# A change to a kernel

A Trainium2 kernel in raw Bass. Each change is traced through the code before it is run; then its result is given, and at the end why.

## The inputs

From the reference program:

~~~python
kernel_name = 'mk_seq_postln_d1_jaxref_r4_6f3937'
_drawn_inputs = setup_inputs
def setup_inputs(seed: int=0):
    np.random.seed(seed)
    _w = jnp.asarray
    def _L0_attn_setup():
        import jax, jax.numpy as jnp
        import numpy as np
        D_MODEL = 256
        N_HEADS = 16
        D_HIDDEN = 1024
        BATCH = 2
        N_CTX = 512
        def _split_heads(t, n_heads):
            B, S, D = t.shape
            return t.reshape(B, S, n_heads, D // n_heads).transpose(0, 2, 1, 3)
        key = jax.random.key(seed)
        ks = jax.random.split(key, 4)
        scale = 0.02
        x = jax.random.normal(ks[0], (BATCH, N_CTX, D_MODEL), dtype=jnp.float32)
        Wk = jax.random.normal(ks[1], (D_MODEL, D_MODEL), dtype=jnp.float32) * scale
        bk = jnp.zeros((D_MODEL,), dtype=jnp.float32)
        Wv = jax.random.normal(ks[2], (D_MODEL, D_HIDDEN), dtype=jnp.float32) * scale
        bv = jnp.zeros((D_HIDDEN,), dtype=jnp.float32)
        Wf = jax.random.normal(ks[3], (D_HIDDEN, D_MODEL), dtype=jnp.float32) * scale
        bf = jnp.zeros((D_MODEL,), dtype=jnp.float32)
        return {'x': x, 'Wk': Wk, 'bk': bk, 'Wv': Wv, 'bv': bv, 'Wf': Wf, 'bf': bf}
    _L0_attn_in = _L0_attn_setup()
    def _L0_ffn_setup():
        import jax, jax.numpy as jnp
        import numpy as np
        DIM = 256
        HIDDEN = 768
        SCALE = 1.0 / 127.0
        def _dequant(w_int, dtype):
            return w_int.astype(dtype) * jnp.asarray(SCALE, dtype)
        key = jax.random.key(seed)
        k_x, k_g, k_u, k_d = jax.random.split(key, 4)
        x = jax.random.normal(k_x, (4, 512, DIM), dtype=jnp.float32)
        w_gate = jax.random.randint(k_g, (HIDDEN, DIM), -127, 128, dtype=jnp.int32)
        w_up = jax.random.randint(k_u, (HIDDEN, DIM), -127, 128, dtype=jnp.int32)
        w_down = jax.random.randint(k_d, (DIM, HIDDEN), -127, 128, dtype=jnp.int32)
        return {'x': x, 'w_gate': w_gate, 'w_up': w_up, 'w_down': w_down}
    _L0_ffn_in = _L0_ffn_setup()
    _d = {'L0_attn_x': _L0_attn_in['x'], 'L0_attn_Wk': _L0_attn_in['Wk'], 'L0_attn_bk': _L0_attn_in['bk'], 'L0_attn_Wv': _L0_attn_in['Wv'], 'L0_attn_bv': _L0_attn_in['bv'], 'L0_attn_Wf': _L0_attn_in['Wf'], 'L0_attn_bf': _L0_attn_in['bf'], 'L0_ffn_w_gate': _L0_ffn_in['w_gate'], 'L0_ffn_w_up': _L0_ffn_in['w_up'], 'L0_ffn_w_down': _L0_ffn_in['w_down']}
    _x0 = _d['L0_attn_x']
    _d['L0_attn_x'] = jax.random.normal(jax.random.fold_in(jax.random.key(seed), 1), (8, 1024, 256), dtype=_x0.dtype)
    del _x0
    return _d
def setup_inputs(seed=0):
    import zlib
    import numpy as np
    out = dict(_drawn_inputs(seed))
    spreads = {'L0_attn_bk': (0.0, 0.8), 'L0_attn_bv': (0.0, 0.372), 'L0_attn_bf': (0.0, 0.1)}
    factors = {'L0_attn_Wk': 5.078, 'L0_attn_Wv': 4.415}
    for name, (base, spread) in spreads.items():
        noise = np.random.default_rng([zlib.crc32(name.encode()), seed]).standard_normal(out[name].shape)
        drawn = base * np.exp(spread * noise) if base else spread * noise
        out[name] = jnp.asarray(drawn.astype(out[name].dtype))
    for name, factor in factors.items():
        out[name] = (out[name] * factor).astype(out[name].dtype)
    return out
~~~

## The kernel

This version passes the check below. Parts that the changes do not touch are left out, as marked.

~~~python
from contextlib import ExitStack
import concourse.bass as bass
from concourse import mybir
F32 = mybir.dt.float32
F32R = mybir.dt.float32r
BF16 = mybir.dt.bfloat16
F16 = mybir.dt.float16
I32 = mybir.dt.int32
ALU = mybir.AluOpType
ACT = mybir.ActivationFunctionType
AX = mybir.AxisListType
P = 128
BANK = 512
MASKED = -1.0e30
EPS = 1.0e-5
HSCALE = 0.125
SQ = 32
LN_EXP = "natural_log_exp_and_others"
QSCALE = 1.0 / 127.0
HSTEP = 64
SROWS = 48
SHROWS = 2
GT = tuple((0, u) for u in range(4)) + tuple((1, u) for u in range(8))
GS = ((0, 0), (4, 0), (5, 0), (2, 0), (6, 0), (7, 0), (1, 0), (4, 1), (5, 1), (3, 0), (6, 1), (7, 1))
NS = 12
NBURST = 8
RINGP = 3
LEAD = 2
PV_AT = (2, 2, 3, 4, 4, 5, 5, 6, 7, 8, 8, 9)
O0_AT = 5
O1_AT = 10
DEN_AT = 11
DEN_COPY_AT = 12
ALONE = 2
JOB_AT = (6, 7, 9)
YSCALE = 2048.0
def walk(eng, steps, first, unroll, rounds, body):
    for r in range(first):
        body(r, 0)
    with eng.Fori(0, rounds) as it:
        for k in range(unroll):
            body(first + k, it)
    for r in range(first + unroll * rounds, steps):
        body(r, 0)
def settle(eng, passed):
    eng.sem_inc(passed, 1)
def after(r, b, lag):
    return divmod(NBURST * r + b - lag, NBURST)
def build(nc, xT, x, Wk, bk, Wv, bv, Wf, bf, wg, wu, wd, out):
    B, D, S = xT.shape
    HV = Wv.shape[1]
    FH = wg.shape[1]
    DH = 16
    H = D // DH
    DV = HV // H
    DC = D // P
    HC = HV // P
    FC = FH // P
    NT = S // P
    PAIRS = B * H // 2
    U = BANK
    UT = U // P
    UNITS = B * S // U
    HPC = P // DH
    assert DH * 8 == P and DV * 2 == P and S == 2 * U and 3 * DH == SROWS and UT == 4
    qd = nc.dram_tensor("q_rows", (3, B, H, DH, S), F32, kind="Internal").ap()
    kd = nc.dram_tensor("k_rows", (3, B, H, DH, S), F32, kind="Internal").ap()
    vd = nc.dram_tensor("v_pairs", (PAIRS, NT, P, P), F32, kind="Internal").ap()
    od = nc.dram_tensor("o_heads", (B, HV, S), F32, kind="Internal").ap()
    sd = nc.dram_tensor("shifts", (PAIRS, 2, SHROWS, S), F32, kind="Internal").ap()
    dd = nc.dram_tensor("denominators", (PAIRS, 2, 2, BANK), F32, kind="Internal").ap()
    rd = nc.dram_tensor("reciprocals", (B, H, S), F32, kind="Internal").ap()
    with ExitStack() as ctx:
        def sb(name, shape, dt, c=ctx):
            return c.enter_context(nc.sbuf_tensor(name, shape, dt))
        def sem(name):
            return ctx.enter_context(nc.semaphore(name))
# ... lines 78 to 103 left out
        RING = 4
        qctx = ExitStack()
        Q = [sb(f"q_stack{i}", [HSTEP + SROWS + SHROWS, S], F32R, qctx) for i in range(RING)]
        qctx.close()
        dn = [dn0, sb("den_wide1", [P, HC, U], F32)]
        K = [sb(f"k_stack{i}", [HSTEP + SROWS + SHROWS, S], F32R) for i in range(RING)]
        V = [sb(f"v_pair{i}", [P, NT, P], F32) for i in range(RING)]
# ... lines 111 to 115 left out
        den_r = sb("den_reciprocal", [P, 8 * S // P], F32)
# ... lines 117 to 122 left out
        def q0_of(t):
            c, u = GT[t]
            return max(BANK * c, P * u)
        def width_of(t):
            return BANK * (GT[t][0] + 1) - q0_of(t)
        W = [sb(f"weights{t}", [P, 2, width_of(t)], F32, abctx) for t in range(NS)]
# ... lines 129 to 150 left out
        rg = [ctx.enter_context(nc.psum_tensor(f"ring{i}", [P, 2, BANK], F32)) for i in range(RINGP)]
        oo = [ctx.enter_context(nc.psum_tensor(f"o_acc{i}", [P, BANK], F32)) for i in range(2)]
# ... lines 153 to 162 left out
        s_wrest = sem("ffn_weights_ready")
        s_passed = {e: sem(f"passed_{e}") for e in ("sp", "act", "pool", "dve")}
# ... lines 165 to 182 left out
        s_st = sem("scoresT_ready")
        s_w = sem("weights_made")
# ... lines 185 to 190 left out
        s_dst = [sem(f"den_stored{i}") for i in range(2)]
        s_dcl = sem("den_compact_loaded")
        s_rec = sem("reciprocals_ready")
        s_rst = sem("reciprocals_stored")
        s_oev = sem("o_copied")
        s_ost = [sem(f"o_stored{i}") for i in range(2)]
# ... lines 197 to 223 left out
        JOBS = [("k", c, 0) for c in range(DC)] + [("v", i, hf) for i in range(UT) for hf in range(2)]
        NB = len(a_banks)
        NJ = len(JOBS)
        NV = NJ - DC
        SHARE = (range(0, 3), range(3, 5), range(5, 8), range(8, 10))
        GROUPS = PAIRS // 4
        def unit_beside(r, it):
            a = r // 4 + ALONE
            return a + it if a < UNITS else None
        def job_at(r, it, b):
            for back in range(2):
                if r - back >= 0 and b + NBURST * back in JOB_AT and unit_beside(r - back, it) is not None:
                    share = SHARE[(r - back) % 4]
                    i = JOB_AT.index(b + NBURST * back) - len(JOB_AT) + len(share)
                    if i >= 0:
                        return share[i], unit_beside(r - back, it)
            return None
        def job_ended(r, it, b):
            return job_at(r, it, b - 1) if b else job_at(r - 1, it, NBURST - 1)
        def bank_of(what, i):
            return rg[(2 * i + (what == "s")) % RINGP]
        def uses(b):
            return [("s" if p % 2 else "t", p // 2) for p in range(RINGP * b, RINGP * (b + 1))]
        def wait_job_copied(eng, a, j):
            if j < DC:
                eng.wait_ge(s_ks, DC * a + j + 1)
            else:
                eng.wait_ge(s_ev, NV * a + j - DC + 1)
        def is_diag(t):
            c, u = GT[t]
            return u >= 4 * c
        def masked(t):
            return sum(is_diag(i) for i in range(t + 1))
        NM = masked(NS - 1)
        ADDS = (1, 2, 3, 7, 8, 9, 10, 11)
        NA = len(ADDS)
        def added(t):
            return sum(i <= t for i in ADDS)
        STEPS_B = PAIRS + 5
        LOOP_B = (STEPS_B, 12, 4, UNITS - ALONE - 4)
        STEPS_C = UNITS + 1
        LOOP_C = (STEPS_C, 3, 2, (UNITS - 6) // 2)
        def unit_of(r, it):
            return r // 2 + it, (r % 2) * U
        @block.sync
        def _(sp):
            def load_x(a, first=False):
                if not first:
                    sp.wait_ge(s_xs, a)
                    settle(sp, s_passed["sp"])
                sp.dma_start(xt[:], xT[bass.ds(a // 2, 1), :, bass.ds(a % 2 * U, U)].rearrange(
                    "o (c p) t -> (o p) c t", p=P)).then_inc(s_xt, 16)
            def store_rows(rows, parts, stored, a):
                for m, split in enumerate(parts):
                    sp.dma_start(rows.rearrange("m b h d t -> m b (h d) t")[m, bass.ds(a // 2, 1), :,
                                                                           bass.ds(a % 2 * U, U)].rearrange(
                        "o (c p) t -> (o p) c t", p=P), split[:].bitcast(F32)).then_inc(stored, 16)
            def store_q(a):
                sp.wait_ge(s_xs, a + 1)
                settle(sp, s_passed["sp"])
                store_rows(qd, (x_hi, x_hi, x_lo), s_qst, a)
            def store_k(a):
                sp.wait_ge(s_ks, DC * (a + 1))
                settle(sp, s_passed["sp"])
                store_rows(kd, (k_hi, k_lo, k_hi), s_kst, a)
            def store_v(a, i):
                sp.wait_ge(s_ev, NV * a + 2 * (i + 1))
                settle(sp, s_passed["sp"])
                sp.dma_start(vd[bass.ds(a // 2 * HC, HC), bass.ds(a % 2 * UT + i, 1)].rearrange(
                    "h o t v -> (o t) h v"), vs[:, i].rearrange("t (h v) -> t h v", v=P)
                    ).then_inc(s_vst[i], 16)
            def load_stacks(r, it):
                n = r + RING * it
                slot = r % RING
                if r % 4 == 0:
                    for stored in (s_qst, s_kst):
                        sp.wait_ge(stored, 16 * 3 * (min(r // 4 + 2, UNITS) + it))
                        settle(sp, s_passed["sp"])
                if r >= RING:
                    sp.wait_ge(s_st, NS * (n - RING + 1))
                    settle(sp, s_passed["sp"])
                for stack, rows in ((Q, qd), (K, kd)):
                    for h in range(2):
                        sp.dma_start(stack[slot][HSTEP * h:HSTEP * h + SROWS, :].bitcast(F32),
                                     rows.rearrange("m b h d t -> m (b h) d t")[:, bass.ds(2 * n + h, 1)].rearrange(
                                         "m o d t -> (o d) m t")).then_inc(s_stack[slot], 16)
            def load_v(r, it):
                n = r + RING * it
                slot = r % RING
                if r % 4 == 0:
                    for stored in s_vst:
                        sp.wait_ge(stored, 16 * (min(r // 4 + 2, UNITS) + it))
                        settle(sp, s_passed["sp"])
                if r >= RING:
                    sp.wait_ge(s_pv, NS * (n - RING + 1))
                    settle(sp, s_passed["sp"])
                sp.dma_start(V[slot][:], vd[bass.ds(n, 1)].rearrange("o k t v -> (o t) k v")
                             ).then_inc(s_v[slot], 16)
            def store_o(r, n):
                sp.wait_ge(s_oev, 2 * (n + 1))
                settle(sp, s_passed["sp"])
                sp.dma_start(od.rearrange("b h t -> (b h) t")[bass.ds(n * P, P), :],
                             osb[r % 2][:]).then_inc(s_ost[r % 2], 16)
            def move_shifts(n):
                sp.wait_ge(s_shs, n + 1)
                settle(sp, s_passed["sp"])
                for i in range(P // SQ):
                    sp.dma_start(sd[bass.ds(n, 1)].rearrange("o h m (u s q) -> (o h m u) s q", s=P // SQ, q=SQ)[:, i],
                                  shiftT[SQ * i:SQ * (i + 1), :].bitcast(F32)).then_inc(s_shd, 16)
            def load_shifts(r, n):
                sp.wait_ge(s_shd, 16 * (P // SQ) * (n + 1))
                settle(sp, s_passed["sp"])
                for h in range(2):
                    row = HSTEP * h + SROWS
                    sp.dma_start(Q[r % RING][row:row + SHROWS, :].bitcast(F32),
                                  sd[bass.ds(n, 1), h].rearrange("o m t -> (o m) t")).then_inc(s_shl[r % RING], 16)
            def store_den(r, n):
                sp.wait_ge(s_dev, n + 1)
                settle(sp, s_passed["sp"])
                sp.dma_start(dd[bass.ds(n, 1)].rearrange("o h c t -> (o h c) t"),
                             den_sb[r % 2][0:P:SQ, :]).then_inc(s_dst[r % 2], 16)
            def load_den(i):
                for stored in s_dst:
                    sp.wait_ge(stored, 16 * 2 * (i + 1))
                    settle(sp, s_passed["sp"])
                sp.dma_start(den_c[:], dd[bass.ds(4 * i, 4)].rearrange("n h c (p f) -> (n h c p) f", f=8 * S // P)
                             ).then_inc(s_dcl, 16)
            def store_rec(i):
                sp.wait_ge(s_rec, i + 1)
                settle(sp, s_passed["sp"])
                sp.dma_start(rd.rearrange("b h (p f) -> (b h p) f", f=8 * S // P)[bass.ds(P * i, P), :],
                             den_r[:]).then_inc(s_rst, 16)
            def attend(r, it):
                n = r + RING * it
                a, k = unit_beside(r, it), r % 4
                if r + 1 < PAIRS:
                    load_stacks(r + 1, it)
                if k == 0 and r >= 4 and unit_beside(r - 4, it) is not None:
                    store_v(unit_beside(r - 4, it), 2)
                    store_v(unit_beside(r - 4, it), 3)
                if r < PAIRS:
                    load_v(r, it)
                if 1 <= r <= PAIRS:
                    move_shifts(n - 1)
                    load_shifts(r - 1, n - 1)
                if a is not None:
                    if k == 1:
                        store_k(a)
                    if k == 2:
                        store_v(a, 0)
                        if r // 4 + ALONE + 1 < UNITS:
                            load_x(a + 1)
                    if k == 3:
                        store_v(a, 1)
                if r % 4 == 3 and 7 <= r < 4 * GROUPS + 7:
                    load_den((r - 7) // 4 + it)
                if 3 <= r < PAIRS + 3:
                    store_o(r - 3, n - 3)
                    store_den(r - 3, n - 3)
                if r % 4 == 1 and 9 <= r < 4 * GROUPS + 9:
                    store_rec((r - 9) // 4 + it)
                if a is not None and k == 0:
                    store_q(a)
                if r == PAIRS - 6:
                    sp.wait_ge(s_job, NJ * UNITS)
                    sp.wait_ge(s_xs, UNITS)
                    sp.wait_ge(s_qst, 16 * 3 * UNITS)
                    sp.wait_ge(s_kst, 16 * 3 * UNITS)
                    for stored in s_vst:
                        sp.wait_ge(stored, 16 * UNITS)
                    for i in range(2):
                        sp.wait_ge(s_ost[i], 16 * (PAIRS // B // 2))
                    sp.wait_ge(s_rst, 16 * 2)
                    load_g(0, 0)
                if r == PAIRS - 4:
                    load_dn(0, 0)
                if r == PAIRS - 2:
                    load_g(1, 0)
                if r == PAIRS + LEAD:
                    sp.wait_ge(s_st, NS * PAIRS)
                    load_dn(1, 0)
            def load_g(r, it):
                b, t0 = unit_of(r, it)
                n = r + 2 * it
                if r >= 2:
                    sp.wait_ge(s_wf, UT * (n - 1))
                    settle(sp, s_passed["sp"])
                    sp.wait_ge(s_y, UT * (n - 1))
                    settle(sp, s_passed["sp"])
                sp.dma_start(g[r % 2][:], od[bass.ds(b, 1), :, t0:t0 + U].rearrange(
                    "o (c p) t -> (o p) c t", p=P)).then_inc(s_g[r % 2], 16)
                sp.dma_start(xn[r % 2][:], x[bass.ds(n * U, U), :].rearrange(
                    "(i p) d -> p i d", p=P)).then_inc(s_xn[r % 2], 16)
            def load_dn(r, it):
                b, t0 = unit_of(r, it)
                n = r + 2 * it
                if r >= 2:
                    sp.wait_ge(s_gn, HC * (n - 1))
                    settle(sp, s_passed["sp"])
                for h in range(2):
                    sp.dma_start(dn[r % 2][DV * h:DV * (h + 1)], rd[bass.ds(b, 1), h:H:2, t0:t0 + U].rearrange(
                        "o c t -> (o c) t").partition_broadcast(DV)).then_inc(s_dn[r % 2], 16)
# ... lines 426 to 433 left out
                load_x(a + 1)
                store_k(a)
                if a == 1:
                    sp.wait_ge(s_krows, 2 * RING)
                    load_stacks(0, 0)
                for i in range(UT):
                    store_v(a, i)
            sp.dma_start(wf_sb[:], Wf.rearrange("(c p) n -> p c n", p=P)).then_inc(s_w_in, 16)
            sp.dma_start(wi_in[0][:].rearrange("p (c n) -> p c n", c=DC),
                         wg.rearrange("(c p) n -> p c n", p=P)).then_inc(s_w_in, 16)
            sp.dma_start(wi_in[1][:].rearrange("p (c n) -> p c n", c=DC),
                         wu.rearrange("(c p) n -> p c n", p=P)).then_inc(s_w_in, 16)
            sp.dma_start(wi_in[2][:].rearrange("p (c n) -> p c n", c=FC),
                         wd.rearrange("(c p) n -> p c n", p=P)).then_inc(s_w_in, 16)
            walk(sp, *LOOP_B, attend)
            store_rec(GROUPS - 1)
            for i in range(2):
                sp.wait_ge(s_ost[i], 16 * PAIRS // 2)
            for i in range(2):
                sp.wait_ge(s_dst[i], 16 * PAIRS // 2)
            sp.wait_ge(s_rst, 16 * GROUPS)
            def finish(r, it):
                n = r + 2 * it
                if r + 2 < UNITS:
                    load_dn(r + 2, it)
                if r + 2 < UNITS:
                    load_g(r + 2, it)
                if r >= 1:
                    sp.wait_ge(s_zn, UT * n)
                    settle(sp, s_passed["sp"])
                    sp.dma_start(out[bass.ds((n - 1) * U, U), :].rearrange("(i p) d -> p i d", p=P),
                                 z[(r - 1) % 2][:]).then_inc(s_out[(r - 1) % 2], 16)
            walk(sp, *LOOP_C, finish)
            for i in range(2):
                sp.wait_ge(s_out[i], 16 * UNITS // 2)
        @block.gpsimd
        def _(pool):
            pool.memset(ident32[:], 0.0).then_inc(s_blank, 1)
            pool.memset(causal[:], 0.0).then_inc(s_blank, 1)
            pool.wait_ge(s_blank, 2)
            pool.affine_select(out=ident32[:], in_=ident32[:], compare_op=ALU.not_equal, fill=1.0, base=0,
                               pattern=[[-1, P]], channel_multiplier=1).then_inc(s_const, 1)
            last = causal[:, BANK - P:BANK]
# ... lines 477 to 485 left out
            def mask(t, rt, n):
                pool.wait_ge(s_w, NS * n + t + 1)
                settle(pool, s_passed["pool"])
                diag = W[t][:, :, 0:P]
                if t == 0:
                    if rt >= 2:
                        pool.wait_ge(s_den, n - 1)
                        settle(pool, s_passed["pool"])
                    pool.affine_select(out=acc0[rt % 2][:, :, 0:P], in_=diag, compare_op=ALU.is_ge, fill=0.0, base=0,
                                       pattern=[[0, 2], [1, P]], channel_multiplier=-1)
                pool.affine_select(out=diag, in_=diag, compare_op=ALU.is_ge, fill=0.0, base=0,
                                   pattern=[[0, 2], [1, P]], channel_multiplier=-1).then_inc(s_sel, 1)
            def add(t, rt, n):
# ... lines 499 to 504 left out
                else:
                    pool.wait_ge(s_w, NS * n + t + 1)
                if t == 7:
                    pool.wait_ge(s_add1, 2 * (n + 1))
# ... lines 509 to 511 left out
                pool.tensor_tensor(dst, other, W[t][:, :, :], ALU.add).then_inc(s_add, 1)
            def attend(r, it):
                n = r + RING * it
                for t in range(NS):
                    if LEAD <= r < PAIRS + LEAD:
                        if is_diag(t):
                            mask(t, r - LEAD, n - LEAD)
                        if t in (2, 3, 4) or t >= 8:
                            add(t - 1, r - LEAD, n - LEAD)
                    if t == 0 and LEAD < r <= PAIRS + LEAD:
                        add(NS - 1, r - LEAD - 1, n - LEAD - 1)
            walk(pool, *LOOP_B, attend)
            def finish(r, it):
                if r >= 1:
                    m = r - 1 + 2 * it
                    for f in range(FC):
                        pool.wait_ge(s_hh, FC * m + f + 1)
                        pool.tensor_tensor(h_lo[:, f], h32[f % 2][:], h_hi[:, f],
                                           ALU.subtract).then_inc(s_hl, 1)
            walk(pool, *LOOP_C, finish)
        @block.tensor
        def _(pe):
            def mm(o, l, r, start, stop):
                return nc.tensor.matmul(o, l, r, start=start, stop=stop)
            def job(j, a, bank, chunks=range(DC)):
                what, i, hf = JOBS[j]
# ... lines 538 to 562 left out
            pe.wait_ge(s_krows, 2 * RING)
            def job_beside(r, it, b):
                found = job_at(r, it, b)
                if found is None:
                    return
                i, a = found
                if i == 0:
                    pe.wait_ge(s_xs, a + 1)
                    wait_job_copied(pe, a - 1, NJ - 1)
                else:
                    wait_job_copied(pe, a, i - 1)
                if b in (6, 7) and r >= LEAD:
                    pe.wait_ge(s_oev, 2 * (r - LEAD + RING * it) + 1)
                job(i, a, oo[0][:])
            def score(j, r, n, it):
                q, k = Q[r % RING], K[r % RING]
                u, kc = GS[j]
                w = min(BANK, P * (u + 1) - BANK * kc)
                if j == 0:
                    pe.wait_ge(s_stack[r % RING], 16 * 4 * (r // RING + it + 1))
                if r >= LEAD and NS * (r - LEAD) + j > 0:
                    pe.wait_ge(s_w, NS * (n - LEAD) + j)
                elif NS * r + j > 1:
                    pe.wait_ge(s_max, NS * n + j - 1)
                for h in range(2):
                    rows = slice(HSTEP * h, HSTEP * h + SROWS)
                    e = mm(bank_of("s", j)[:, h, 0:w], q[rows, P * u:P * (u + 1)], k[rows, BANK * kc:BANK * kc + w],
                           True, True)
                e.then_inc(s_sc, 1)
            def scoreT(t, rt, n, it):
                q, k = Q[rt % RING], K[rt % RING]
                c, u = GT[t]
                if t == 0:
                    pe.wait_ge(s_shl[rt % RING], 16 * 2 * (rt // RING + it + 1))
                if rt + LEAD < PAIRS or (rt + LEAD == PAIRS and t < 2):
                    pe.wait_ge(s_max, NS * (n + LEAD) + t - 1)
                else:
                    pe.wait_ge(s_w, NS * n + t - 2)
                for h in range(2):
                    rows = slice(HSTEP * h, HSTEP * h + SROWS + SHROWS)
                    e = mm(bank_of("t", t)[:, h, 0:width_of(t)], k[rows, P * u:P * (u + 1)],
                           q[rows, q0_of(t):q0_of(t) + width_of(t)], True, True)
                e.then_inc(s_st, 1)
            def weigh(t, r, rp, n, it):
                c, u = GT[t]
                if t == 0:
                    pe.wait_ge(s_v[rp % RING], 16 * (rp // RING + it + 1))
                    found = job_at(r, it, JOB_AT[-1] - NBURST)
                    if found:
                        wait_job_copied(pe, found[1], found[0])
                    if rp >= 1:
                        pe.wait_ge(s_oev, 2 * (n - 1) + 1)
                if t == 4 and rp >= 1:
                    pe.wait_ge(s_dev, n)
                pe.wait_ge(s_w, NS * n + t + 1)
                if is_diag(t):
                    pe.wait_ge(s_sel, NM * n + masked(t))
                for h in range(2):
                    e = mm(oo[c][DV * h:DV * (h + 1), BANK - width_of(t):BANK],
                           V[rp % RING][:, u, DV * h:DV * (h + 1)], W[t][:, h, :], u == 0, u == 4 * c + 3)
                e.then_inc(s_pv, 1)
            def denominators(rn, n):
                pe.wait_ge(s_oev, 2 * (n + 1))
                pe.wait_ge(s_add, NA * (n + 1))
                for h in range(2):
                    for c in range(2):
                        row = SQ * (2 * h + c)
                        e = mm(oo[1][row:row + SQ, :], ones[:], (acc0[rn % 2] if c == 0 else acc1)[:, h, :], True, True)
                e.then_inc(s_den, 1)
            def attend(r, it):
                n = r + RING * it
                for b in range(NBURST):
                    for what, i in uses(b):
                        if what == "t" and LEAD <= r < PAIRS + LEAD:
                            scoreT(i, r - LEAD, n - LEAD, it)
                        if what == "s" and r < PAIRS:
                            score(i, r, n, it)
                    for t in range(NS):
                        back, at = after(r, b, NBURST * LEAD + PV_AT[t])
                        if 0 <= back < PAIRS and at == 0:
                            weigh(t, r, back, n + back - r, it)
                    back, at = after(r, b, NBURST * LEAD + DEN_AT)
                    if 0 <= back < PAIRS and at == 0:
                        denominators(back, n + back - r)
                    job_beside(r, it, b)
            walk(pe, *LOOP_B, attend)
            pe.wait_ge(s_wrest, 3)
            wf_ps, yt_ps, dn_ps = (rg[i][:].rearrange("p h n -> p (h n)") for i in (0, 1, 1))
            gate_ps = [rg[2][:, 0], oo[0][:]]
            up_ps = [rg[2][:, 1], oo[1][:]]
            def wf_product(r, n, tiles):
                for i in tiles:
                    if i == 0 and r > 0:
                        pe.wait_ge(s_y, UT * n)
                    for c in range(HC):
                        if i == 0:
                            pe.wait_ge(s_gelu, HC * n + c + 1)
                        e = mm(wf_ps[:, D * i:D * (i + 1)], g[r % 2][:, c, P * i:P * (i + 1)], wf_sb[:, c],
                               c == 0, c == HC - 1)
                    e.then_inc(s_wf, 1)
            def transpose_y(r, m):
                if r > 0:
                    pe.wait_ge(s_z, UT * m)
                for i in range(UT):
                    pe.wait_ge(s_yn, UT * m + i + 1)
                    for c in range(DC):
                        e = nc.tensor.transpose(yt_ps[:, BANK * c + P * i:BANK * c + P * (i + 1)],
                                                y[r % 2][:, i, P * c:P * (c + 1)], ident32[:])
                e.then_inc(s_yt, 1)
            def gate_up(r, m):
                pe.wait_ge(s_yl, DC * (m + 1))
                if r == 0:
                    pe.wait_ge(s_oev, 2 * PAIRS)
                    pe.wait_ge(s_dev, PAIRS)
                for f in range(FC):
                    if r > 0 or f >= 2:
# ... lines 679 to 681 left out
                        for c in range(DC):
                            for k, part_ in enumerate((y_hi, y_lo)):
                                e = mm(ps, w[:, c, cols], part_[:, c], c + k == 0, c == DC - 1 and k == 1)
                    e.then_inc(s_gu, 1)
            def down(m):
                for i in range(UT):
                    for f in range(FC):
                        if i == 0:
                            pe.wait_ge(s_hl, FC * m + f + 1)
                        for k, part_ in enumerate((h_hi, h_lo)):
                            e = mm(dn_ps[:, D * i:D * (i + 1)], part_[:, f, P * i:P * (i + 1)], wd_sb[:, f],
                                   f + k == 0, f == FC - 1 and k == 1)
                    e.then_inc(s_dn_ps, 1)
            def finish(r, it):
                n = r + 2 * it
                if r < UNITS:
                    wf_product(r, n, (0, 1))
                if r >= 1:
                    transpose_y(r - 1, n - 1)
                if r < UNITS:
                    wf_product(r, n, (2,))
                if r >= 1:
                    gate_up(r - 1, n - 1)
                if r < UNITS:
                    wf_product(r, n, (3,))
                if r >= 1:
                    down(n - 1)
            walk(pe, *LOOP_C, finish)
        @block.scalar
        def _(act):
            def copy(o, i):
                return nc.scalar.activation(o, i, ACT.Copy)
            act.preload_act_table_set(LN_EXP)
            def copy_v(j, a, bank, first=False):
                what, i, hf = JOBS[j]
                act.wait_ge(s_job, NJ * a + j + 1)
                if not first and hf == 0:
                    act.wait_ge(s_vst[i], 16 * a)
                copy(vs[:, i, BANK * hf:BANK * (hf + 1)], bank).then_inc(s_ev, 1)
# ... lines 721 to 724 left out
            act.wait_ge(s_const, 4)
            act.wait_ge(s_wrest, 3)
            def exponent(t, rt, n):
                act.wait_ge(s_st, NS * n + t + 1)
                if rt >= 1:
                    act.wait_ge(s_pv, NS * (n - 1) + t + 1)
                    if t in (4, 5, 6):
                        act.wait_ge(s_add1, 2 * (n - 1) + (1 if t < 6 else 2))
                    else:
                        act.wait_ge(s_add, NA * (n - 1) + added(max(t, 1)))
                nc.scalar.activation(W[t][:, :, :], bank_of("t", t)[:, :, 0:width_of(t)], ACT.Exp).then_inc(s_w, 1)
            def copy_o(c, ro, n, it):
                act.wait_ge(s_pv, NS * n + (NS if c else 4))
                if c == 0 and ro >= 2:
                    act.wait_ge(s_ost[ro % 2], 16 * (ro // 2 + (RING // 2) * it))
                copy(osb[ro % 2][:, BANK * c:BANK * (c + 1)], oo[c][:]).then_inc(s_oev, 1)
            def copy_den(rn, n, it):
                act.wait_ge(s_den, n + 1)
                if rn >= 2:
                    act.wait_ge(s_dst[rn % 2], 16 * (rn // 2 + (RING // 2) * it))
                copy(den_sb[rn % 2][:], oo[1][:]).then_inc(s_dev, 1)
            def gelus(r, n, slices=range(HC)):
                for c in slices:
                    act.wait_ge(s_gn, HC * n + c + 1)
                    nc.scalar.activation(g[r % 2][:, c], g[r % 2][:, c], ACT.Gelu,
                                         bias=bv_sb[:, c:c + 1]).then_inc(s_gelu, 1)
            def attend(r, it):
                n = r + RING * it
                for b in range(NBURST):
                    ended = job_ended(r, it, b)
                    if ended and ended[0] >= DC:
                        copy_v(ended[0], ended[1], oo[0][:])
                    back, at = after(r, b, NBURST * LEAD + DEN_COPY_AT)
                    if 0 <= back < PAIRS and at == 0:
                        copy_den(back, n + back - r, it)
                    for what, t in uses(b):
                        if what == "t" and LEAD <= r < PAIRS + LEAD:
                            exponent(t, r - LEAD, n - LEAD)
                    back, at = after(r, b, NBURST * LEAD + O0_AT)
                    if 0 <= back < PAIRS and at == 0:
                        copy_o(0, back, n + back - r, it)
                    back, at = after(r, b, NBURST * LEAD + O1_AT)
                    if 0 <= back < PAIRS and at == 0:
                        copy_o(1, back, n + back - r, it)
                    if r == PAIRS + LEAD and b == 0:
                        gelus(0, 0, range(3))
                    if r == PAIRS + LEAD and b == 3:
                        gelus(0, 0, range(3, HC))
            walk(act, *LOOP_B, attend)
            gate_ps = [rg[2][:, 0], oo[0][:]]
            def finish(r, it):
                n = r + 2 * it
                if r >= 1:
                    m = n - 1
                    act.wait_ge(s_yt, m + 1)
                    for c in range(DC):
                        nc.scalar.activation(y_hi[:, c], rg[1][:, c], ACT.Copy,
                                             scale=YSCALE).then_inc(s_yh, 1)
                    for f in range(FC + 1):
                        if f < FC:
                            act.wait_ge(s_gu, FC * m + f + 1)
                            nc.scalar.activation(sg[f % 2][:], gate_ps[f % 2], ACT.Silu,
                                                 scale=QSCALE / YSCALE).then_inc(s_si, 1)
                        if f > 0:
                            if f == 1 and r >= 2:
                                act.wait_ge(s_dn_ps, UT * m)
                            act.wait_ge(s_h, FC * m + f)
                            copy(h_hi[:, f - 1], h32[(f - 1) % 2][:]).then_inc(s_hh, 1)
                if r + 1 < UNITS:
                    gelus(r + 1, n + 1)
                a0, a1 = (0 if r < UNITS else UT), (2 * UT if r >= 1 else UT)
                act.preload_act_table_set(LN_EXP)
                act.wait_ge(s_mv, n + 1)
                nc.scalar.activation(lnvar[:, a0:a1], mv[:, a0:a1, 1], ACT.Ln, bias=eps_sb[:]).then_inc(s_lv, 1)
                act.wait_ge(s_lv, n + 1)
                nc.scalar.activation(rstd0[:, a0:a1], lnvar[:, a0:a1], ACT.Exp, scale=-0.5).then_inc(s_r0, 1)
            walk(act, *LOOP_C, finish)
        @block.vector
        def _(dve):
# ... lines 804 to 806 left out
            def split_weights(k, hi, lo, landed, loaded):
                dve.wait_ge(loaded, 16)
                v.tensor_copy(hi[:], landed[:]).then_inc(s_w_hi, 1)
                dve.wait_ge(s_w_hi, k + 1)
                v.tensor_tensor(lo[:], landed[:], hi[:].bitcast(F32), ALU.subtract).then_inc(s_wkv, 1)
            def ffn_weights():
                dve.wait_ge(s_w_in, 16 * 6)
                for dst, src in ((wg_sb, wi_in[0]), (wu_sb, wi_in[1]), (wd_sb, wi_in[2])):
                    v.tensor_copy(dst[:].rearrange("p c n -> p (c n)"), src[:]).then_inc(s_wrest, 1)
            def x_part1(a, first=False):
                dve.wait_ge(s_xt, 16 * (a + 1))
                if not first:
                    dve.wait_ge(s_job, NJ * a)
                    dve.wait_ge(s_qst, 16 * 3 * a)
                v.tensor_copy(x_hi[:], xt[:]).then_inc(s_xhi, 1)
            def x_part2(a):
                dve.wait_ge(s_xhi, a + 1)
                v.tensor_tensor(x_lo[:], xt[:], x_hi[:].bitcast(F32), ALU.subtract).then_inc(s_xs, 1)
            def k_part1(a, c, bank, first=False):
                dve.wait_ge(s_job, NJ * a + c + 1)
                if not first:
                    dve.wait_ge(s_kst, 16 * 3 * a)
                v.tensor_scalar(k_hi[:, c], bank, bk_sb[:, c:c + 1], None, ALU.add).then_inc(s_khi, 1)
            def k_part2(a, c, bank):
                dve.wait_ge(s_khi, DC * a + c + 1)
                v.scalar_tensor_tensor(k_lo[:, c], bank, bk_sb[:, c:c + 1], k_hi[:, c].bitcast(F32),
                                       ALU.add, ALU.subtract).then_inc(s_ks, 1)
# ... lines 834 to 846 left out
            def top(j, r, n):
                u, kc = GS[j]
                w = min(BANK, P * (u + 1) - BANK * kc)
                dve.wait_ge(s_sc, NS * n + j + 1)
                if kc == 0 and u >= 4:
                    v.tensor_reduce(part[r % 2][:, u - 4, :], bank_of("s", j)[:, :, 0:w], AX.X, ALU.max).then_inc(s_max, 1)
                    return
                settle(dve, s_passed["dve"])
                if kc == 1:
                    dve.wait_ge(s_max, NS * n + GS.index((u, 0)) + 1)
                    settle(dve, s_passed["dve"])
                for h in range(2):
                    e = v.tensor_tensor_reduce(
                        out=scrap[j % 2][h][:, 0:w], in0=bank_of("s", j)[:, h, 0:w], in1=causal[:, BANK - w:BANK], scale=1.0,
                        scalar=part[r % 2][:, u - 4, h:h + 1] if kc else MASKED, op0=ALU.add, op1=ALU.max,
                        accum_out=rowmax[r % 2][:, h, u:u + 1])
                e.then_inc(s_max, 1)
            def shift_hi(r, n):
                dve.wait_ge(s_max, NS * (n + 1))
                if r >= 1:
                    dve.wait_ge(s_shs, n)
                v.tensor_copy(shift_parts[:, :, 0], rowmax[r % 2][:]).then_inc(s_shp, 1)
            def shift_lo(r, n):
                dve.wait_ge(s_shp, 2 * n + 1)
                v.tensor_tensor(shift_parts[:, :, 1], rowmax[r % 2][:], shift_parts[:, :, 0].bitcast(F32),
                                ALU.subtract).then_inc(s_shp, 1)
            def shift_turn(r, n):
                dve.wait_ge(s_shp, 2 * n + 2)
                if r >= 1:
                    dve.wait_ge(s_shd, 16 * (P // SQ) * n)
                settle(dve, s_passed["dve"])
                v.transpose(shiftT[:].bitcast(F32),
                            shift_parts[:].rearrange("p h m u -> p (h m u)").bitcast(F32)).then_inc(s_shs, 1)
            def begin_sum(rt, n):
                dve.wait_ge(s_w, NS * n + 6)
                if rt >= 1:
                    dve.wait_ge(s_den, n)
                v.tensor_tensor(acc1[:], W[4][:], W[5][:], ALU.add).then_inc(s_add1, 1)
            def carry_sum(n):
                dve.wait_ge(s_w, NS * n + 7)
                dve.wait_ge(s_add1, 2 * n + 1)
                v.tensor_tensor(acc1[:], acc1[:], W[6][:], ALU.add).then_inc(s_add1, 1)
            def reciprocals(i, first):
                dve.wait_ge(s_dcl, 16 * (i + 1))
                if not first:
                    dve.wait_ge(s_rst, 16 * i)
                v.reciprocal(den_r[:], den_c[:]).then_inc(s_rec, 1)
            def norm(r, it, slices):
                n = r + 2 * it
                for c in slices:
                    if c == 0:
                        dve.wait_ge(s_dn[r % 2], 32 * (r // 2 + it + 1))
                        dve.wait_ge(s_g[r % 2], 16 * (r // 2 + it + 1))
                    v.tensor_tensor(g[r % 2][:, c], g[r % 2][:, c], dn[r % 2][:, c], ALU.mult).then_inc(s_gn, 1)
            def attend(r, it):
                n = r + RING * it
                a, k = unit_beside(r, it), r % 4
                for b in range(NBURST):
                    ended = job_ended(r, it, b)
                    if ended and ended[0] < DC:
                        k_part1(ended[1], ended[0], oo[0][:])
                        k_part2(ended[1], ended[0], oo[0][:])
                    if b == 5 and LEAD <= r < PAIRS + LEAD:
                        carry_sum(n - LEAD)
                    for what, j in uses(b):
                        if what == "s" and r < PAIRS:
                            top(j, r, n)
                    if b == 4 and LEAD <= r < PAIRS + LEAD:
                        begin_sum(r - LEAD, n - LEAD)
                    if a is not None and k == 0:
                        if b == 2:
                            x_part1(a)
                        if b == 4:
                            x_part2(a)
                    if b == 2 and 1 <= r <= PAIRS:
                        shift_hi(r - 1, n - 1)
                        shift_lo(r - 1, n - 1)
                        shift_turn(r - 1, n - 1)
                    if b == 7 and PAIRS <= r < PAIRS + 2:
                        norm(0, 0, range(4 * (r - PAIRS), 4 * (r - PAIRS + 1)))
                    if b == 7 and r == 0:
                        ffn_weights()
                    if b == 5 and k == 0 and 8 <= r < 4 * GROUPS + 8:
                        reciprocals((r - 8) // 4 + it, r == 8)
            walk(dve, *LOOP_B, attend)
            for i in range(2):
                dve.wait_ge(s_ost[i], 16 * PAIRS // 2)
            for i in range(2):
                dve.wait_ge(s_dst[i], 16 * PAIRS // 2)
            wf_ps, yt_ps, dn_ps = (rg[i][:].rearrange("p h n -> p (h n)") for i in (0, 1, 1))
            up_ps = [rg[2][:, 1], oo[1][:]]
            def statistics(i, src, made_, count):
                dve.wait_ge(made_, count)
                return v.bn_stats(stats[:, i], src)
            def finish(r, it):
                n = r + 2 * it
                w, f0 = r < UNITS, r >= 1
                def add_x(tiles):
                    for i in tiles:
                        dve.wait_ge(s_wf, UT * n + (i | 1) + 1)
                        v.tensor_tensor(y_pre[:, i], wf_ps[:, D * i:D * (i + 1)], xn[r % 2][:, i],
                                        ALU.add).then_inc(s_y, 1)
                if f0:
                    m = n - 1
# ... lines 951 to 963 left out
                if f0:
                    if r >= 2:
                        dve.wait_ge(s_zn, UT * m)
                    for f in range(FC):
# ... lines 968 to 972 left out
                        if r + 1 < UNITS:
                            norm(r + 1, it, (f,) if f < FC - 1 else range(f, HC))
                elif r + 1 < UNITS:
                    norm(r + 1, it, range(HC))
                if w:
                    add_x((2, 3))
# ... lines 979 to 996 left out
                dve.wait_ge(s_r0, n + 1)
                sl = slice(a0, a1)
                v.scalar_tensor_tensor(newt[:, 0, sl], mv[:, sl, 1], EPS, rstd0[:, sl],
                                       ALU.add, ALU.mult).then_inc(s_nw, 1)
                dve.wait_ge(s_nw, 4 * n + 1)
                v.tensor_tensor(newt[:, 1, sl], newt[:, 0, sl], rstd0[:, sl], ALU.mult).then_inc(s_nw, 1)
                dve.wait_ge(s_nw, 4 * n + 2)
                v.tensor_scalar(newt[:, 2, sl], newt[:, 1, sl], -0.5, 1.5, ALU.mult, ALU.add).then_inc(s_nw, 1)
                dve.wait_ge(s_nw, 4 * n + 3)
                v.tensor_tensor(rstd[:, sl], newt[:, 2, sl], rstd0[:, sl], ALU.mult).then_inc(s_nw, 1)
                dve.wait_ge(s_nw, 4 * n + 4)
                if w:
                    for i in range(UT):
                        v.tensor_scalar(y[r % 2][:, i], y_pre[:, i], mv[:, i, 0:1], rstd[:, i:i + 1],
                                        ALU.subtract, ALU.mult).then_inc(s_yn, 1)
                if f0:
                    if r >= 3:
                        dve.wait_ge(s_out[(r - 1) % 2], 16 * ((r - 1) // 2 + it))
                    for i in range(UT):
                        a = UT + i
                        v.tensor_scalar(z[(r - 1) % 2][:, i], z_pre[:, i], mv[:, a, 0:1], rstd[:, a:a + 1],
                                        ALU.subtract, ALU.mult).then_inc(s_zn, 1)
            walk(dve, *LOOP_C, finish)
def kernel(**inputs):
    import concourse.bacc as bacc
    import numpy as np
    from concourse.bass_utils import run_bass_kernel_spmd
    a = {k.removeprefix("L0_"): np.asarray(v) for k, v in inputs.items()}
    x = a["attn_x"]
    arrays = {
        "xT": np.ascontiguousarray(x.transpose(0, 2, 1)),
# ... lines 1028 to 1033 left out
    }
    nc = bacc.Bacc("TRN2", target_bir_lowering=False, num_devices=1)
    args = [nc.dram_tensor(f"in_{n}", v.shape, mybir.dt.from_np(v.dtype), kind="ExternalInput").ap()
            for n, v in arrays.items()]
    out = nc.dram_tensor("out", (x.shape[0] * x.shape[1], x.shape[2]), F32, kind="ExternalOutput").ap()
    build(nc, *args, out)
    r = run_bass_kernel_spmd(nc, [{f"in_{n}": v for n, v in arrays.items()}], core_ids=[0])
    return r.results[0]["out"].reshape(x.shape)
~~~

## The check

Each version is built for the chip and then run in the instruction-level simulator with its race detector on. The run must end, and the outputs must be finite and agree with the reference within bounds. A version can fail by a data race, a semaphore race, a deadlock, NaN or inf, wrong values, a read of memory that it has not written, or a refusal by the build. The simulator fills memory that was never written with NaN and refuses most reads of bytes that still belong to an earlier tile.

## Change 1, to the kernel above

~~~diff
--- before.py
+++ after.py
@@ -356,6 +356,9 @@
             def attend(r, it):
                 n = r + RING * it
                 a, k = unit_beside(r, it), r % 4
+                if r == PAIRS + LEAD:
+                    sp.wait_ge(s_st, NS * PAIRS)
+                    load_dn(1, 0)
                 if r + 1 < PAIRS:
                     load_stacks(r + 1, it)
                 if k == 0 and r >= 4 and unit_beside(r - 4, it) is not None:
@@ -399,9 +402,6 @@
                     load_dn(0, 0)
                 if r == PAIRS - 2:
                     load_g(1, 0)
-                if r == PAIRS + LEAD:
-                    sp.wait_ge(s_st, NS * PAIRS)
-                    load_dn(1, 0)
             def load_g(r, it):
                 b, t0 = unit_of(r, it)
                 n = r + 2 * it
@@ -446,18 +446,20 @@
             sp.dma_start(wi_in[2][:].rearrange("p (c n) -> p c n", c=FC),
                          wd.rearrange("(c p) n -> p c n", p=P)).then_inc(s_w_in, 16)
             walk(sp, *LOOP_B, attend)
-            store_rec(GROUPS - 1)
             for i in range(2):
                 sp.wait_ge(s_ost[i], 16 * PAIRS // 2)
             for i in range(2):
                 sp.wait_ge(s_dst[i], 16 * PAIRS // 2)
-            sp.wait_ge(s_rst, 16 * GROUPS)
             def finish(r, it):
                 n = r + 2 * it
                 if r + 2 < UNITS:
                     load_dn(r + 2, it)
                 if r + 2 < UNITS:
                     load_g(r + 2, it)
+                if r == 0:
+                    store_rec(GROUPS - 1)
+                if r == 1:
+                    sp.wait_ge(s_rst, 16 * GROUPS)
                 if r >= 1:
                     sp.wait_ge(s_zn, UT * n)
                     settle(sp, s_passed["sp"])
@@ -629,24 +631,6 @@
                         row = SQ * (2 * h + c)
                         e = mm(oo[1][row:row + SQ, :], ones[:], (acc0[rn % 2] if c == 0 else acc1)[:, h, :], True, True)
                 e.then_inc(s_den, 1)
-            def attend(r, it):
-                n = r + RING * it
-                for b in range(NBURST):
-                    for what, i in uses(b):
-                        if what == "t" and LEAD <= r < PAIRS + LEAD:
-                            scoreT(i, r - LEAD, n - LEAD, it)
-                        if what == "s" and r < PAIRS:
-                            score(i, r, n, it)
-                    for t in range(NS):
-                        back, at = after(r, b, NBURST * LEAD + PV_AT[t])
-                        if 0 <= back < PAIRS and at == 0:
-                            weigh(t, r, back, n + back - r, it)
-                    back, at = after(r, b, NBURST * LEAD + DEN_AT)
-                    if 0 <= back < PAIRS and at == 0:
-                        denominators(back, n + back - r)
-                    job_beside(r, it, b)
-            walk(pe, *LOOP_B, attend)
-            pe.wait_ge(s_wrest, 3)
             wf_ps, yt_ps, dn_ps = (rg[i][:].rearrange("p h n -> p (h n)") for i in (0, 1, 1))
             gate_ps = [rg[2][:, 0], oo[0][:]]
             up_ps = [rg[2][:, 1], oo[1][:]]
@@ -660,6 +644,29 @@
                         e = mm(wf_ps[:, D * i:D * (i + 1)], g[r % 2][:, c, P * i:P * (i + 1)], wf_sb[:, c],
                                c == 0, c == HC - 1)
                     e.then_inc(s_wf, 1)
+            def attend(r, it):
+                n = r + RING * it
+                for b in range(NBURST):
+                    for what, i in uses(b):
+                        if what == "t" and LEAD <= r < PAIRS + LEAD:
+                            scoreT(i, r - LEAD, n - LEAD, it)
+                        if what == "s" and r < PAIRS:
+                            score(i, r, n, it)
+                    for t in range(NS):
+                        back, at = after(r, b, NBURST * LEAD + PV_AT[t])
+                        if 0 <= back < PAIRS and at == 0:
+                            weigh(t, r, back, n + back - r, it)
+                        if r == PAIRS + LEAD and b == 0 and t == 9:
+                            pe.wait_ge(s_wrest, 3)
+                            pe.wait_ge(s_w, NS * (PAIRS - 1) + 10)
+                            wf_product(0, 0, (0,))
+                    if r == PAIRS + LEAD and b in (1, 3, 4):
+                        wf_product(0, 0, (max(b - 1, 1),))
+                    back, at = after(r, b, NBURST * LEAD + DEN_AT)
+                    if 0 <= back < PAIRS and at == 0:
+                        denominators(back, n + back - r)
+                    job_beside(r, it, b)
+            walk(pe, *LOOP_B, attend)
             def transpose_y(r, m):
                 if r > 0:
                     pe.wait_ge(s_z, UT * m)
@@ -694,6 +701,8 @@
                     e.then_inc(s_dn_ps, 1)
             def finish(r, it):
                 n = r + 2 * it
+                if r == 0:
+                    return
                 if r < UNITS:
                     wf_product(r, n, (0, 1))
                 if r >= 1:
@@ -767,9 +776,7 @@
                     if 0 <= back < PAIRS and at == 0:
                         copy_o(1, back, n + back - r, it)
                     if r == PAIRS + LEAD and b == 0:
-                        gelus(0, 0, range(3))
-                    if r == PAIRS + LEAD and b == 3:
-                        gelus(0, 0, range(3, HC))
+                        gelus(0, 0)
             walk(act, *LOOP_B, attend)
             gate_ps = [rg[2][:, 0], oo[0][:]]
             def finish(r, it):
@@ -922,17 +929,13 @@
                         shift_hi(r - 1, n - 1)
                         shift_lo(r - 1, n - 1)
                         shift_turn(r - 1, n - 1)
-                    if b == 7 and PAIRS <= r < PAIRS + 2:
-                        norm(0, 0, range(4 * (r - PAIRS), 4 * (r - PAIRS + 1)))
+                    if b in (3, 7) and r == PAIRS:
+                        norm(0, 0, range(b - 3, b + 1))
                     if b == 7 and r == 0:
                         ffn_weights()
-                    if b == 5 and k == 0 and 8 <= r < 4 * GROUPS + 8:
+                    if b == 5 and k == 0 and 8 <= r < 4 * GROUPS + 4:
                         reciprocals((r - 8) // 4 + it, r == 8)
             walk(dve, *LOOP_B, attend)
-            for i in range(2):
-                dve.wait_ge(s_ost[i], 16 * PAIRS // 2)
-            for i in range(2):
-                dve.wait_ge(s_dst[i], 16 * PAIRS // 2)
             wf_ps, yt_ps, dn_ps = (rg[i][:].rearrange("p h n -> p (h n)") for i in (0, 1, 1))
             up_ps = [rg[2][:, 1], oo[1][:]]
             def statistics(i, src, made_, count):
@@ -1009,6 +1012,8 @@
                     for i in range(UT):
                         v.tensor_scalar(y[r % 2][:, i], y_pre[:, i], mv[:, i, 0:1], rstd[:, i:i + 1],
                                         ALU.subtract, ALU.mult).then_inc(s_yn, 1)
+                if r == 0:
+                    reciprocals(GROUPS - 1, False)
                 if f0:
                     if r >= 3:
                         dve.wait_ge(s_out[(r - 1) % 2], 16 * ((r - 1) // 2 + it))
~~~

### Trace

1. Hunks, in order.
 - SP `attend`: `load_dn(1, 0)` and its `s_st` wait move from the end of r=66 to its start (dn[1], rd, s_dn[1]).
 - SP tail: `store_rec(15)` moves into `finish(0)`, and the `s_rst` total moves into `finish(1)`, both behind the loads (den_r, rd).
 - PE: `attend` is redefined after `wf_product`. At r=66 it runs `wf_product(0, 0, ...)` for tiles 0 to 3 (rg[0], g[0], s_wf), and `finish(0)` returns at once.
 - ACT: all eight gelus run at r=66, b=0 (g[0], s_gelu).
 - DVE: `norm(0)` moves to r=64, b=3 and b=7. `reciprocals(15)` moves to the end of `finish(0)`. The s_ost and s_dst waits go.

2. Constants: PAIRS=64, UNITS=16, GROUPS=16, NS=12, HC=8, UT=4. LOOP_B is (69, 12, 4, 10): steps 0–11, ten rounds of r=12–15, then the tail r=52–68 with it=0. LOOP_C is (17, 3, 2, 5). The tests `r == 64` and `r == 66` fire only in the tail, once each.

3. Does `load_dn(1,0)` overwrite live Q? den_wide1 takes 8·512·4 = 16 KiB after `qctx.close()`, the space of four Q stacks at 4 KiB each. `sp.wait_ge(s_st, NS * PAIRS)` asks for 768, the last `scoreT` of pair 63, which PE issues in r=65. Stack and shift loads end at r=62 and r=64, and PE consumes them before that count. The wait travels with the load, so Q is dead.

4. Can that wait, now ahead of `store_o(63)` and `store_den(63)`, block a producer? PE r=65 needs exponents and PV of pairs 62 and 63. The ACT copy with the largest need, `copy_o(0)` of pair 63 at r=65, b=5, waits s_ost[1] >= 16·31, whose last store is `store_o(61)` at SP r=64. Pair 62's copy needs `store_o(60)` at r=63. Both are issued before r=66, so there is no cycle.

5. `norm(0)` at r=64, b=3 covers range(0,4) and at b=7 range(4,8): eight slices, s_gn = 8. It waits s_dn[0] >= 32 and s_g[0] >= 16, posted by loads SP issues at r=60 and r=58. Those loads depend on nothing DVE does at or after r=64.

6. PE at r=66, b=0. `after(66, 0, 16 + PV_AT[t])` gives at==0 for PV_AT=8, so t=9 and t=10 with back=63. After t=9's `weigh` comes the wait s_w >= 12·63+10 = 766, then tile 0. `bank_of("t", 9)` is rg[18 % 3] = rg[0]; t=10 is rg[2] and t=11 is rg[1]. Thus exponent 9 is the last reader of rg[0] and 766 is exactly its count. Score uses ended at r=63, and their consumers were waited for by later ring uses.

7. Accumulation groups: tile 0 (c=0..7) ends before `weigh(10)`. At b=1 `weigh(11)` precedes tile 1; b=3 gives max(2,1)=2 and b=4 gives 3. Tiles 0 and 1 fill the first bank of rg[0], tiles 2 and 3 the second. The PSUM page of the Trainium skill warns that a second open group's start clears bits over the bank, but each group here is complete before the next opens. The PV groups run in oo, other banks. DVE reads a bank through `(i | 1) + 1`, so it reads bank 0 only after tiles 0 and 1, while PE may fill bank 1. No bank is shared.

8. Do gelus supply tile 0? ACT reaches r=66, b=0 after exponent 11 of pair 63. That needs `weigh(11)` of pair 62 (r=65, b=1) and Pool's add 11 of pair 62 (r=65). The gelus then need only s_gn up to 8 from r=64. `copy_o(1)` comes at b=2 and `copy_den` at b=4, while PE's `denominators` at b=3 waits s_oev >= 128. The order is acyclic.

9. `finish(0)` returning on PE drops only the four tiles already run; s_wf is 4 afterwards. At r=1, tile 0 waits s_y >= 4. `transpose_y(0)` writes rg[1]: PE passed `weigh(11)`'s s_w >= 768, so exponent 11 had read it. `gate_up` keeps the s_oev and s_dev waits for oo.

10. `reciprocals`: `r < 68` leaves i=0..14, the last at r=64. i=15 runs in `finish(0)`, waiting s_dcl >= 256 from `load_den(15)` at SP r=67, and s_rst >= 240. `load_den(15)` overwrites den_c only after `store_rec(14)` at r=65 waited s_rec >= 15, so group 14 was read.

11. SP `finish(0)`: `load_g(2)` needs s_wf >= 4 and s_y >= 4, which PE r=66 and DVE `finish(0)` produce. DVE needs dn[1] (issued at r=66) and ACT's statistics chain. Then `store_rec(15)` waits s_rec >= 16, posted at the end of DVE `finish(0)`. Nothing in that chain needs the store first, so no hang.

12. `load_dn(2)` and `load_dn(3)` now precede the full s_rst wait. Are groups 2 and 3 (batch 1) landed? `store_rec(14)` waited s_rec >= 15, and `reciprocals(14)` waited s_rst >= 224, so stores 0–13 are complete. Each reciprocal waits for the previous store, so only one store is in flight and increments cannot mix. `store_rec(15)` writes batch 7 rows, first read by `load_dn(14)` at r=12, behind `s_rst, 16 * GROUPS` at r=1. Ordered.

13. The removed DVE waits covered the last DMA reads of osb and den_sb. DVE's `finish(0)` writes y_pre, y[0] and statistics. s_wf >= 2 now also no longer implies `denominators` or Pool's last add. Would a tail tile share bytes with osb, den_sb, W or acc? Those allocations are left out, so no overlap can be shown. Later writes are covered: `reciprocals(15)` inherits s_dst 512 from `load_den(15)`, and `norm(2)` inherits the s_ost total through `load_dn(2)`. This stays the open risk.

14. Operands are the same instructions on the same engines; `wf_product` and wf_ps are defined before the new `attend`. den_r is allocated in the outer context, so its own scope outlives phase B.

15. Weighing: the printed counts close, and no cycle or uncovered read appears. The riskiest new access is tile 0 into rg[0], closed by `pe.wait_ge(s_w, NS * (PAIRS - 1) + 10)`. A race through hidden reuse by early tail tiles remains possible but is not shown. The forecast is a pass.

Verdict before the run: it passes the check (chance of passing: 63 in 100).

### Result

The version passed the check. It also gave the right result on a Trainium2 chip.

## Why change 1 passed

A near version failed with a data race:

~~~text
RaceCondition: Single-core race (core 0)
WRITE(den_reciprocal) without proper synchronization with prior op READ(den_reciprocal) that updates reciprocals_stored to 256, but this WRITE only waited on reciprocals_stored >= 240. The prior op is SDMA packets on HWDGE queue of SP (qSPDynamicHW) engines 0,1,2,3,4,5,6,7,8,9,10,11,12,13,14,15 (#1060 on engine 0).
Prior Instruction I-1447 :  SP DMACopy out=[dt.float32@reciprocals_set+122880:[[64, 128], [1, 64]]] in=[dt.float32@den_reciprocal_set:[[64, 128], [1, 64]]] queue=qSPDynamicHW mode=Copy oob_is_err=True cce_op=AluOpType.bypass single_packet=False ant_dge_precooked=True  update:S[reciprocals_stored]+=16
[cut]
~~~

From that version to this one:

~~~diff
--- before.py
+++ after.py
@@ -934,5 +934,5 @@
                     if b == 7 and r == 0:
                         ffn_weights()
-                    if b == 5 and k == 0 and 8 <= r < 4 * GROUPS + 5:
+                    if b == 5 and k == 0 and 8 <= r < 4 * GROUPS + 4:
                         reciprocals((r - 8) // 4 + it, r == 8)
             walk(dve, *LOOP_B, attend)
~~~

The place most easily broken is the split of `reciprocals`: group 15 moves out of `attend` into DVE's `finish(0)`, so it must leave `attend`. `STEPS_B` is 69, so r=68 exists, with k=0 and i=(68-8)/4=15. The bound `r < 4 * GROUPS + 4` is 68, so `attend` stops at r=64, i=14, and `reciprocals(GROUPS - 1, False)` is the only write of group 15.

The near version's bound, 69, admits r=68 too. That first `reciprocals(15)` brings `s_rec` to 16, which releases `store_rec(15)` in SP's `finish(0)`. The message's offset 122880 is 15·128·64: that store, reading `den_r` and bringing `reciprocals_stored` to 256. DVE's second `reciprocals(15)` then rewrites `den_r` waiting only for 16·15 = 240. The part of the message shown does not name the writing instruction, but in the printed code only `reciprocals(15)` writes `den_r` behind a wait of 240, and only its second call can come after that store.

The rule, from the code and the message: rewriting `den_r` must wait for the DMA that reads it. With one call, 240 covers stores 0 to 14, and store 15 waits for `s_rec` 16, which only that call posts. The DMA page agrees that the full semaphore count is the completion signal.

The trace in hindsight. The forecast was right. Step 10 decided it: `r < 68` leaves i=0..14, and i=15 runs in `finish(0)` behind `s_dcl` 256 and `s_rst` 240; steps 11 and 12 add the order of `store_rec(15)` and its readers. The trace did not spell out that a second call at r=68 would race, but its count excludes that call. The `r=12` of step 12 is the trip n=12, which `LOOP_C` runs as r=4 with it=4.

Step 13 rested on left-out allocations. The pass settles its doubt for the checker: no race through reused tail buffers was reported. On the chip, the right result covers that run only.

To carry over. When the last trip of a producer moves out of a loop, count the old loop's bound against its step total so that the trip runs once; a second run's wait counts only the earlier stores, not the store its first run released.
